# A change to a kernel

A Trainium2 kernel in Tile for eight cores. Each change is traced through the code before it is run; then its result is given, and at the end why.

## The reference

~~~python
import numpy as np
import jax
import jax.numpy as jnp
def _softmax(x, axis=-1):
    return jax.nn.softmax(x, axis=axis)
def _gelu(x):
    return jax.nn.gelu(x, approximate=True)
def _silu(x):
    return jax.nn.silu(x)
def _sigmoid(x):
    return jax.nn.sigmoid(x)
def _layernorm(x, axis=-1, eps=1e-05):
    m = jnp.mean(x, axis=axis, keepdims=True)
    v = jnp.var(x, axis=axis, keepdims=True)
    return (x - m) / jnp.sqrt(v + eps)
def _scatter_add(tgt, idx, src, axis=0):
    return tgt.at[idx].add(src)
def _segment_sum(src, seg, n):
    return jax.ops.segment_sum(src, seg, n)
kernel_name = 'mk_adaln_ffn_d1_seqx_r2_6b2e8a'
def setup_float32(seed: int=0):
    np.random.seed(seed)
    _w = jnp.asarray
    def _rec_inputs():
        import jax
        import jax.numpy as jnp
        _rk = jax.random.key(0)
        x = -0.000125 + 0.9999 * jax.random.normal(jax.random.fold_in(_rk, 1), (32, 128, 2048), jnp.float32)
        _lenS = 128 - jax.random.randint(jax.random.fold_in(_rk, 7), (32,), 0, max(1, 128 // 4) + 1, jnp.int32)
        _lenS2 = 128 - jax.random.randint(jax.random.fold_in(_rk, 8), (32,), 0, max(1, 128 // 4) + 1, jnp.int32)
        cond_128 = 0.0061147 + 1.02565 * jax.random.normal(jax.random.fold_in(_rk, 11), (32, 128), jnp.float32)
        return (x, cond_128)
    x, cond_128 = _rec_inputs()
    def _L0_cond_setup():
        import jax, jax.numpy as jnp
        import numpy as np
        K = 8
        T = 1.0
        D_EMBD = 128
        IN_C = 128
        OUT_C = 128
        BS = 32
        H = 2048
        HID = 128
        key = jax.random.key(0)
        ks = jax.random.split(key, 10)
        s = lambda fan_in: 1.0 / np.sqrt(fan_in)
        return {'x': jax.random.normal(ks[0], (BS, IN_C, H), dtype=jnp.float32), 'embedding': jax.random.normal(ks[1], (BS, D_EMBD), dtype=jnp.float32), 'W0': jax.random.normal(ks[2], (D_EMBD, HID), dtype=jnp.float32) * s(D_EMBD), 'b0': jnp.zeros((HID,), dtype=jnp.float32), 'W1': jax.random.normal(ks[3], (HID, HID), dtype=jnp.float32) * s(HID), 'b1': jnp.zeros((HID,), dtype=jnp.float32), 'W2': jax.random.normal(ks[4], (HID, K), dtype=jnp.float32) * s(HID), 'b2': jnp.zeros((K,), dtype=jnp.float32), 'weight': jax.random.normal(ks[5], (K, OUT_C, IN_C, 1), dtype=jnp.float32) * s(IN_C), 'bias_k': jax.random.normal(ks[6], (K, OUT_C), dtype=jnp.float32) * 0.1}
    _L0_cond_all = _L0_cond_setup()
    _L0_cond_in = {k: v for k, v in _L0_cond_all.items() if k in ('W0', 'b0', 'W1', 'b1', 'W2', 'b2', 'weight', 'bias_k')}
    del _L0_cond_all
    def _L0_ffn_setup():
        import jax, jax.numpy as jnp
        import numpy as np
        @jax.custom_vjp
        def ste_sign(w):
            return jnp.sign(w)
        def _ste_fwd(w):
            return (jnp.sign(w), w)
        def _ste_bwd(w, g):
            mask = ((w > -1) & (w < 1)).astype(g.dtype)
            return (g * mask,)
        ste_sign.defvjp(_ste_fwd, _ste_bwd)
        key = jax.random.key(0)
        k = jax.random.split(key, 6)
        B, S, H, O, E = (4, 1024, 2048, 2048, 8)
        return {'x': jax.random.normal(k[0], (B, S, H), dtype=jnp.float32), 'weight': jax.random.normal(k[1], (O, H), dtype=jnp.float32) * 0.02, 'bias': jax.random.normal(k[2], (O,), dtype=jnp.float32) * 0.02, 'gate_w': jax.random.normal(k[3], (E, H), dtype=jnp.float32) * 0.02, 'in_channel_scale': jax.random.normal(k[4], (E, H), dtype=jnp.float32), 'out_channel_scale': jax.random.normal(k[5], (E, O), dtype=jnp.float32)}
    _L0_ffn_all = _L0_ffn_setup()
    _L0_ffn_in = {k: v for k, v in _L0_ffn_all.items() if k in ('weight', 'bias', 'gate_w', 'in_channel_scale', 'out_channel_scale')}
    del _L0_ffn_all
    return {'x': x, 'cond_128': cond_128, 'L0_cond_W0': _L0_cond_in['W0'], 'L0_cond_b0': _L0_cond_in['b0'], 'L0_cond_W1': _L0_cond_in['W1'], 'L0_cond_b1': _L0_cond_in['b1'], 'L0_cond_W2': _L0_cond_in['W2'], 'L0_cond_b2': _L0_cond_in['b2'], 'L0_cond_weight': _L0_cond_in['weight'], 'L0_cond_bias_k': _L0_cond_in['bias_k'], 'L0_ffn_weight': _L0_ffn_in['weight'], 'L0_ffn_bias': _L0_ffn_in['bias'], 'L0_ffn_gate_w': _L0_ffn_in['gate_w'], 'L0_ffn_in_channel_scale': _L0_ffn_in['in_channel_scale'], 'L0_ffn_out_channel_scale': _L0_ffn_in['out_channel_scale']}
def reference_float32(x, cond_128, L0_cond_W0, L0_cond_b0, L0_cond_W1, L0_cond_b1, L0_cond_W2, L0_cond_b2, L0_cond_weight, L0_cond_bias_k, L0_ffn_weight, L0_ffn_bias, L0_ffn_gate_w, L0_ffn_in_channel_scale, L0_ffn_out_channel_scale):
    import jax
    import jax.numpy as jnp
    def _L0_cond_ref(x, embedding, W0, b0, W1, b1, W2, b2, weight, bias_k):
        import jax, jax.numpy as jnp
        import numpy as np
        K = 8
        T = 1.0
        D_EMBD = 128
        IN_C = 128
        OUT_C = 128
        BS = 32
        H = 2048
        HID = 128
        h = jax.nn.gelu(embedding @ W0 + b0, approximate=False)
        h = jax.nn.gelu(h @ W1 + b1, approximate=False)
        att = jax.nn.softmax((h @ W2 + b2) / T, axis=-1)
        agg_w = jnp.einsum('bk,koi->boi', att, weight[..., 0])
        agg_b = att @ bias_k
        out = jnp.einsum('boi,bih->boh', agg_w, x) + agg_b[:, :, None]
        return out
    def _L0_ffn_ref(x, weight, bias, gate_w, in_channel_scale, out_channel_scale):
        import jax, jax.numpy as jnp
        import numpy as np
        @jax.custom_vjp
        def ste_sign(w):
            return jnp.sign(w)
        def _ste_fwd(w):
            return (jnp.sign(w), w)
        def _ste_bwd(w, g):
            mask = ((w > -1) & (w < 1)).astype(g.dtype)
            return (g * mask,)
        ste_sign.defvjp(_ste_fwd, _ste_bwd)
        B, S, H = x.shape
        xf = x.reshape(-1, H)
        router_logits = xf @ gate_w.T
        routing = jax.nn.softmax(router_logits.astype(jnp.float32), axis=1).astype(x.dtype)
        in_scale = routing @ in_channel_scale
        out_scale = routing @ out_channel_scale
        wb = ste_sign(weight)
        out = xf * in_scale @ wb.T * out_scale + bias
        return out.reshape(B, S, -1)
    x = x + _L0_ffn_ref(_L0_cond_ref(x, cond_128, L0_cond_W0, L0_cond_b0, L0_cond_W1, L0_cond_b1, L0_cond_W2, L0_cond_b2, L0_cond_weight, L0_cond_bias_k), L0_ffn_weight, L0_ffn_bias, L0_ffn_gate_w, L0_ffn_in_channel_scale, L0_ffn_out_channel_scale)
    return x
_drawn_inputs = setup_float32
def setup_float32(seed=0):
    import zlib
    import numpy as np
    out = dict(_drawn_inputs(seed))
    spreads = {'L0_cond_b0': (0.0, 0.1), 'L0_cond_b1': (0.0, 0.1), 'L0_cond_b2': (0.0, 0.1)}
    factors = {'L0_ffn_bias': 6.988}
    for name, (base, spread) in spreads.items():
        noise = np.random.default_rng([zlib.crc32(name.encode()), seed]).standard_normal(out[name].shape)
        drawn = base * np.exp(spread * noise) if base else spread * noise
        out[name] = jnp.asarray(drawn.astype(out[name].dtype))
    for name, factor in factors.items():
        out[name] = (out[name] * factor).astype(out[name].dtype)
    return out
def setup_inputs():
    return {k: jnp.asarray(v).astype(jnp.bfloat16) for k, v in setup_float32(0).items()}
def reference(**inputs):
    out = reference_float32(**{k: v.astype(jnp.float32) for k, v in inputs.items()})
    return jax.tree.map(lambda v: v.astype(jnp.bfloat16), out)
~~~

## The kernel

This version passes the check below.

~~~python
import concourse.bass as bass
import concourse.tile as tile
from concourse import mybir
from concourse.masks import make_identity
from concourse.libnrt import PhysicalAddress
from concourse.kernels.custom_comms.operand import get_peer_info
from concourse.replica_groups import logical_to_physical_core_id
from contextlib import ExitStack
BF = mybir.dt.bfloat16
F32 = mybir.dt.float32
ACTF = mybir.ActivationFunctionType
ALU = mybir.AluOpType
AX = mybir.AxisListType
CORES = ("core_a", "core_b", "hbm")
def input_shard_spec():
    return {
        "x": (CORES, None, None),
        "cond_128": (CORES, None),
    }
def kernel(tc, ins, outs):
    nc = tc.nc
    out = outs[0].rearrange("b o h -> (b o) h")
    P = 128
    NB = 4
    H = 2048
    HC = H // P
    NJ = 4
    JW = 512
    SL = JW // 8
    E = 8
    NR = NJ * NB
    ND = 7
    G = 16
    x = ins["x"]
    W = ins["L0_ffn_weight"].rearrange("(j r q) h -> j r q h", j=NJ, r=8)
    PE, POOL = mybir.EngineType.PE, mybir.EngineType.Pool
    with ExitStack() as ctx:
        const = ctx.enter_context(tc.tile_pool(name="const", bufs=1))
        work = ctx.enter_context(tc.tile_pool(name="work", bufs=2))
        ps_z = ctx.enter_context(tc.tile_pool(name="ps_z", bufs=2, space=bass.MemoryType.PSUM))
        ps_s = ctx.enter_context(tc.tile_pool(name="ps_s", bufs=2, space=bass.MemoryType.PSUM))
        ps_m = ctx.enter_context(tc.tile_pool(name="ps_m", bufs=2, space=bass.MemoryType.PSUM))
        recv = const.tile([P, 7, NR - ND, JW], BF, name="recv")
        rx = nc.dram_tensor("rx_rounds", [7, ND, P, JW], BF)
        wt = const.tile([P, NJ, 8, HC * SL], BF, name="wt")
        wts = const.tile([P, NJ, HC, SL], BF, name="wts")
        cc = ctx.enter_context(tc.collective(replica_groups=[list(range(8))], sems=NJ + NR,
                                             shared_outs=[recv[:], rx[:], wt[:]]))
        sched = ExitStack()
        sched.enter_context(tc.manual_schedule(engines={PE, POOL}))
        def ctile(shape, dt, name):
            return const.tile(shape, dt, name=name)
        def column(v):
            return v.rearrange("(d o) -> d o", o=1)
        embT = ctile([P, NB], BF, "embT")
        W0 = ctile([P, P], BF, "W0")
        W1 = ctile([P, P], BF, "W1")
        W2 = ctile([P, E], BF, "W2")
        b01 = ctile([P, 2], BF, "b01")
        b01f = ctile([P, 2], F32, "b01f")
        warm = ctile([P, 2], F32, "warm")
        b2Pf = ctile([P, 1], F32, "b2Pf")
        b2 = ctile([P, E], BF, "b2")
        wkP = ctile([P, E, P], BF, "wkP")
        bkP = ctile([P, P], BF, "bkP")
        wn = ctile([P, H], BF, "wn")
        xs = [ctile([P, H], BF, f"x{b}") for b in range(NB)]
        fb = ctile([P, H], BF, "fb")
        sc = ctile([P, H], BF, "sc")
        ident = ctile([P, P], BF, "ident")
        ones = ctile([P, P], BF, "ones")
        nc.vector.memset(b01f[:], 0.0)
        nc.vector.memset(sc[:], 0.0)
        nc.vector.memset(bkP[:], 0.0)
        nc.vector.memset(ones[:], 1.0 / G)
        nc.sync.dma_start(out=embT[:], in_=ins["cond_128"].rearrange("b d -> d b"),
                          allow_slow_non_contiguous=True)
        nc.scalar.dma_start(out=W0[:], in_=ins["L0_cond_W0"][:, :])
        nc.sync.dma_start(out=b01[:, 0:1], in_=column(ins["L0_cond_b0"]), allow_slow_non_contiguous=True)
        nc.scalar.dma_start(out=W1[:], in_=ins["L0_cond_W1"][:, :])
        nc.scalar.activation(warm[:], b01f[:], ACTF.Gelu)
        nc.scalar.dma_start(out=b01[:, 1:2], in_=column(ins["L0_cond_b1"]), allow_slow_non_contiguous=True)
        nc.scalar.dma_start(out=W2[:], in_=ins["L0_cond_W2"][:, :])
        pid = nc.sync.partition_id()
        def load_w(j):
            k = j % 2
            nc.sync.dma_start(out=wn[k * SL:(k + 1) * SL, :],
                              in_=W[j, bass.ds(pid, 1), :, :].rearrange("r q h -> (r q) h"))
        load_w(0)
        nc.sync.dma_start(out=wkP[:], in_=ins["L0_cond_weight"].rearrange("k (g e) i u -> (k g) e (i u)", e=E))
        for hf in range(2):
            nc.sync.dma_start(out=xs[0][:, hf * 1024:(hf + 1) * 1024], in_=x[0, :, hf * 1024:(hf + 1) * 1024])
        load_w(1)
        make_identity(nc, ident[:])
        nc.gpsimd.dma_start(out=b2[:], in_=ins["L0_cond_b2"].rearrange("(o k) -> o k", o=1).broadcast_to([P, E]))
        nc.gpsimd.dma_start(out=bkP[:].rearrange("(k g) o -> k g o", g=G)[:, 0, :], in_=ins["L0_cond_bias_k"][:, :])
        nc.gpsimd.dma_start(out=sc[96:96 + E, :], in_=ins["L0_ffn_gate_w"][:, :])
        nc.gpsimd.dma_start(out=sc[0:E, :], in_=ins["L0_ffn_in_channel_scale"][:, :])
        nc.gpsimd.dma_start(out=sc[32:32 + E, :], in_=ins["L0_ffn_in_channel_scale"][:, :])
        nc.gpsimd.dma_start(out=sc[64:64 + E, :], in_=ins["L0_ffn_out_channel_scale"][:, :])
        rpad, rT, rTo = [], [], []
        for i in range(2):
            rpad.append(ctile([P, 4, 32], BF, f"rpad{i}"))
            nc.gpsimd.memset(rpad[i][:], 0.0)
        for b in range(NB):
            rT.append(ctile([P, P], BF, f"rT{b}"))
            rTo.append(ctile([P, P], BF, f"rTo{b}"))
            nc.gpsimd.memset(rTo[b][:], 0.0)
        nc.vector.tensor_copy(b01f[:], b01[:])
        W2r = ctile([P, E, G], BF, "W2r")
        nc.vector.tensor_copy(W2r[:], W2[:].unsqueeze(2).broadcast_to([P, E, G]))
        mask = ctile([P, G], BF, "mask")
        maskf = ctile([P, G], F32, "maskf")
        nc.vector.reduce_sum(maskf[:], ident[:].rearrange("p (k g) -> p g k", g=G), axis=AX.X)
        nc.vector.tensor_copy(mask[:], maskf[:])
        b2k = ctile([P, E], F32, "b2k")
        nc.vector.reduce_sum(b2k[:], ident[:].rearrange("p (k g) -> p k g", g=G), axis=AX.X)
        nc.vector.tensor_tensor(b2k[:], b2k[:], b2[:], ALU.mult)
        nc.vector.reduce_sum(b2Pf[:], b2k[:], axis=AX.X)
        def mtile(name):
            return ps_m.tile([P, 2, 512], F32, name=name, tag="m")
        def stile(name, shape, dt):
            return ps_s.tile(shape, dt, name=name, tag="s")
        h1p = mtile("h1p")
        nc.tensor.matmul(h1p[:, 0, 0:NB], W0[:], embT[:], start=True, stop=True)
        h1 = ctile([P, NB], BF, "h1")
        nc.scalar.activation(h1[:], h1p[:, 0, 0:NB], ACTF.Gelu, bias=b01f[:, 0:1])
        h2p = mtile("h2p")
        nc.tensor.matmul(h2p[:, 0, 0:NB], W1[:], h1[:], start=True, stop=True)
        h2 = ctile([P, NB], BF, "h2")
        nc.scalar.activation(h2[:], h2p[:, 0, 0:NB], ACTF.Gelu, bias=b01f[:, 1:2])
        attp = mtile("attp")
        for b in range(NB):
            nc.tensor.matmul(attp[:, 0, b * E:(b + 1) * E], h2[:, b:b + 1].broadcast_to([P, P]), W2[:],
                             start=True, stop=True)
        nc.tensor.matmul(attp[:, 1, 0:NB], W2r[:].rearrange("p k g -> p (k g)"), h2[:], start=True, stop=True)
        lg = ctile([P, NB, E], F32, "lg")
        nc.vector.tensor_tensor(lg[:], attp[:, 0, 0:NB * E].rearrange("p (b k) -> p b k", k=E),
                                b2[:].unsqueeze(1).broadcast_to([P, NB, E]), ALU.add)
        mx = ctile([P, NB], F32, "mx")
        nc.vector.reduce_max(mx[:], lg[:], axis=AX.X)
        lgT = ctile([P, NB], F32, "lgT")
        nc.vector.scalar_tensor_tensor(lgT[:], attp[:, 1, 0:NB], b2Pf[:, 0:1], mx[:], op0=ALU.add, op1=ALU.subtract)
        exT = ctile([P, NB], BF, "exT")
        nc.scalar.activation(exT[:], lgT[:], ACTF.Exp)
        sel = ctile([P, NB, G], BF, "sel")
        nc.vector.tensor_tensor(sel[:], mask[:].unsqueeze(1).broadcast_to([P, NB, G]),
                                exT[:].unsqueeze(2).broadcast_to([P, NB, G]), ALU.mult)
        def transpose_w(j):
            k = j % 2
            wp = stile("wp", [P, HC, SL], BF)
            for c in range(HC):
                nc.tensor.transpose(wp[:, c, :], wn[k * SL:(k + 1) * SL, c * P:(c + 1) * P],
                                    ident[k * SL:(k + 1) * SL, k * SL:(k + 1) * SL])
            nc.scalar.activation(wts[:, j], wp[:], ACTF.Sign)
        def gather_w(j):
            cc.remote_dma_broadcast_einops(wt[:, j], wts[:, j].rearrange("p c q -> p (c q)"),
                                           remote_sem=cc.sems[j], repeat="R p f -> S p R f")
            cc.wait_inc(cc.sems[j], 16, acquire=[wt[:, j]])
        transpose_w(0)
        gather_w(0)
        load_w(2)
        awp = stile("awp", [P, E, NB * G], F32)
        for e in range(E):
            nc.tensor.matmul(awp[:, e, :], wkP[:, e, :], sel[:].rearrange("p b g -> p (b g)"), start=True, stop=True)
        smp = mtile("smp")
        nc.tensor.matmul(smp[:, 0, 0:NB], ones[:], exT[:], start=True, stop=True)
        rs = ctile([P, NB], F32, "rs")
        nc.vector.reciprocal(rs[:], smp[:, 0, 0:NB])
        aws = []
        for b in range(NB):
            aw = ctile([P, P], BF, f"aw{b}")
            nc.vector.tensor_scalar(aw[:].rearrange("p (g e) -> p e g", e=E),
                                    awp[:].rearrange("p e (b g) -> p e b g", g=G)[:, :, b, :],
                                    rs[:, b:b + 1], None, op0=ALU.mult)
            aws.append(aw)
        att = ctile([P, NB], BF, "att")
        nc.vector.tensor_tensor(att[:], exT[:], rs[:], ALU.mult)
        abp = mtile("abp")
        for b in range(NB):
            nc.tensor.matmul(abp[:, 0, b * P:(b + 1) * P], att[:, b:b + 1].broadcast_to([P, P]), bkP[:],
                             start=True, stop=True)
        ab = ctile([P, NB, P], F32, "ab")
        nc.scalar.copy(ab[:].rearrange("p b t -> p (b t)"), abp[:, 0, :])
        def gate_t():
            gTp = stile("gTp", [P, HC * E], BF)
            for c in range(HC):
                nc.tensor.transpose(gTp[:, c * E:(c + 1) * E], sc[96:96 + E, c * P:(c + 1) * P],
                                    ident[96:96 + E, 96:96 + E])
            nc.vector.tensor_copy(gT[:].rearrange("p c e -> p (c e)"), gTp[:])
        gT = ctile([P, HC, E], BF, "gT")
        us = [ctile([P, HC, P], BF, f"yT{b}") for b in range(NB)]
        def y_part(b):
            yT = us[b]
            yps = [mtile("yp"), mtile("yp")]
            for q in (0, 2, 1, 3):
                yp = yps[q // 2][:, q % 2, :]
                biased = q >= 2
                if biased:
                    nc.tensor.matmul(yp, att[:, b:b + 1].broadcast_to([P, P]),
                                     bkP[:].unsqueeze(1).broadcast_to([P, 4, P]),
                                     start=True, stop=False, skip_group_check=True)
                for c4 in range(4):
                    c = q * 4 + c4
                    nc.tensor.matmul(yp[:, c4 * P:(c4 + 1) * P], xs[b][:, c * P:(c + 1) * P], aws[b][:],
                                     start=not biased, stop=True, skip_group_check=True)
                dst = yT[:, q * 4:(q + 1) * 4, :]
                src = yp.rearrange("p (c t) -> p c t", t=P)
                if biased:
                    nc.scalar.copy(dst, src)
                else:
                    nc.vector.tensor_tensor(dst, src, ab[:, b, :].unsqueeze(1).broadcast_to([P, 4, P]), ALU.add)
        def route_part(b):
            yT = us[b]
            lp = stile("lp", [P, E], F32)
            order = [q * 4 + c4 for q in (0, 2, 1, 3) for c4 in range(4)]
            for n, c in enumerate(order):
                nc.tensor.matmul(lp[:], yT[:, c, :], gT[:, c, :], start=(n == 0), stop=(n == HC - 1))
            nm = work.tile([P, 1], F32, name="nm")
            nc.vector.tensor_reduce(nm[:], lp[:], axis=AX.X, op=ALU.max, negate=True)
            re = work.tile([P, E], F32, name="re")
            rsum = work.tile([P, 1], F32, name="rsum")
            nc.scalar.activation(re[:], lp[:], ACTF.Exp, bias=nm[:, 0:1], accum_out=rsum[:, 0:1])
            rrec = work.tile([P, 1], F32, name="rrec")
            nc.vector.reciprocal(rrec[:], rsum[:])
            rp = rpad[b % 2]
            nc.vector.tensor_scalar(rp[:, :, 0:E], re[:].unsqueeze(1).broadcast_to([P, 4, E]), rrec[:, 0:1], None,
                                    op0=ALU.mult)
        def u_part(b):
            yT = us[b]
            rTp = stile("rTp", [P, P], BF)
            nc.tensor.transpose(rTp[:], rpad[b % 2][:].rearrange("p a b -> p (a b)"), ident[:])
            nc.vector.tensor_copy(rT[b][:], rTp[:])
            nc.vector.tensor_copy(rTo[b][64:64 + E, :], rTp[64:64 + E, :])
            for hf in range(2):
                sp = mtile("sp")
                for c4 in range(4):
                    for g in range(2):
                        c = hf * 8 + g * 4 + c4
                        nc.tensor.matmul(sp[:, g, c4 * P:(c4 + 1) * P],
                                         sc[32 * g:32 * g + E, c * P:(c + 1) * P], rT[b][32 * g:32 * g + E, :],
                                         start=True, stop=True)
                for g in range(2):
                    cs = slice(hf * 8 + g * 4, hf * 8 + g * 4 + 4)
                    nc.vector.tensor_tensor(yT[:, cs, :], yT[:, cs, :],
                                            sp[:, g, :].rearrange("p (c t) -> p c t", t=P), ALU.mult)
        zst = []
        def main(j, t):
            op = stile("op", [P, JW], F32)
            nc.tensor.matmul(op[:], rTo[t][:], sc[:, j * JW:(j + 1) * JW], start=True, stop=True)
            osb = work.tile([P, JW], BF, name="osb")
            nc.scalar.copy(osb[:], op[:])
            zo = xs[t][:, j * JW:(j + 1) * JW]
            nc.vector.tensor_tensor(zo, zo, fb[:, j * JW:(j + 1) * JW], ALU.add)
            zp = ps_z.tile([P, 512], F32, name="zp", tag="z")
            wv = wt[:, j].rearrange("p r (c q) -> p c r q", q=SL)
            for c in range(HC):
                nc.tensor.matmul(zp[:].rearrange("p (r q) -> p r q", q=SL), us[t][:, c, :], wv[:, c],
                                 start=(c == 0), stop=(c == HC - 1))
            zm = work.tile([P, JW], BF, name="zm")
            nc.vector.tensor_tensor(zm[:], zp[:], osb[:], ALU.mult)
            nc.vector.tensor_tensor(zo, zm[:], zo, ALU.add)
            zst.append((j, t, zo))
        y_part(0)
        gate_t()
        route_part(0)
        transpose_w(1)
        nc.gpsimd.dma_start(out=xs[1][:], in_=x[1])
        gather_w(1)
        load_w(3)
        u_part(0)
        nc.gpsimd.dma_start(out=fb[:], in_=ins["L0_ffn_bias"].rearrange("(o k) -> o k", o=1).broadcast_to([P, H]))
        for b in range(2, NB):
            nc.gpsimd.dma_start(out=xs[b][:], in_=x[b])
        transpose_w(2)
        gather_w(2)
        main(0, 0)
        y_part(1)
        transpose_w(3)
        gather_w(3)
        route_part(1)
        main(1, 0)
        u_part(1)
        main(0, 1)
        y_part(2)
        route_part(2)
        main(1, 1)
        u_part(2)
        main(0, 2)
        y_part(3)
        route_part(3)
        main(1, 2)
        u_part(3)
        main(0, 3)
        main(1, 3)
        for j in (2, 3):
            for t in range(NB):
                main(j, t)
        sched.close()
        for arm in tc.SwitchCoreId([mybir.EngineType.Pool, mybir.EngineType.SP], n=128):
            me = arm.logical % 8
            base = arm.logical - me
            at = lambda r: PhysicalAddress.from_phys(
                logical_to_physical_core_id(base + r, arm.node_id_4), node_id=arm.node_id_4)
            def slot(r, s):
                return rx[s, r] if r < ND else recv[:, s, r - ND, :]
            if me != 0:
                peer = get_peer_info(arm.pa, at(0))
                for r in range(NR):
                    cc.remote_dma(slot(r, me - 1), zst[r][2], remote_sem=cc.sems[NJ + r],
                                  pid=peer.peer_pid, routing_id=peer.peer_routing_id,
                                  dma_engine_mask=peer.peer_dma_mask)
            else:
                cc.wait_entry_barrier(synchronizes=[recv[:], rx[:]])
                tot = sum(get_peer_info(at(s), arm.pa).peer_dma_mask.bit_count() for s in range(1, 8))
                for r in range(NR):
                    j, t, zo = zst[r]
                    cols = slice(j * JW, (j + 1) * JW)
                    nc.sync.dma_start(out=out[t * P:(t + 1) * P, cols], in_=zo)
                    o4 = out.rearrange("(s t p) h -> s t p h", s=8, p=P)[1:8, t, :, cols]
                    if r < ND:
                        src = rx[:, r]
                        cc.wait_inc(cc.sems[NJ + r], tot, acquire=[src])
                        nc.sync.dma_start(out=o4, in_=src)
                    else:
                        src = recv[:, :, r - ND, :]
                        cc.wait_inc(cc.sems[NJ + r], tot, acquire=[src])
                        nc.sync.dma_start(out=o4.rearrange("s p h -> p s h"), in_=src)
~~~

## The check

Each version is built for the chip and then run in the instruction-level simulator with its race detector on. The run must end, and the outputs must be finite and agree with the reference within bounds. A version can fail by a data race, a semaphore race, a deadlock, NaN or inf, wrong values, a read of memory that it has not written, or a refusal by the build. The simulator fills memory that was never written with NaN and refuses most reads of bytes that still belong to an earlier tile. Tile gives a tile its slot at its first write; tiles of one tag take their slots in the order in which the code first writes them, while other ready work may be reordered; a deadlock over slots is found when the kernel is built.

## Change 1, to the kernel above

~~~diff
--- before.py
+++ after.py
@@ -31,23 +31,24 @@
     NR = NJ * NB
     ND = 7
     G = 16
+    HH = HC // 2
     x = ins["x"]
     W = ins["L0_ffn_weight"].rearrange("(j r q) h -> j r q h", j=NJ, r=8)
-    PE, POOL = mybir.EngineType.PE, mybir.EngineType.Pool
+    PE, POOL, ACT = mybir.EngineType.PE, mybir.EngineType.Pool, mybir.EngineType.Activation
     with ExitStack() as ctx:
         const = ctx.enter_context(tc.tile_pool(name="const", bufs=1))
         work = ctx.enter_context(tc.tile_pool(name="work", bufs=2))
         ps_z = ctx.enter_context(tc.tile_pool(name="ps_z", bufs=2, space=bass.MemoryType.PSUM))
         ps_s = ctx.enter_context(tc.tile_pool(name="ps_s", bufs=2, space=bass.MemoryType.PSUM))
-        ps_m = ctx.enter_context(tc.tile_pool(name="ps_m", bufs=2, space=bass.MemoryType.PSUM))
+        ps_m = ctx.enter_context(tc.tile_pool(name="ps_m", bufs=4, space=bass.MemoryType.PSUM))
         recv = const.tile([P, 7, NR - ND, JW], BF, name="recv")
         rx = nc.dram_tensor("rx_rounds", [7, ND, P, JW], BF)
-        wt = const.tile([P, NJ, 8, HC * SL], BF, name="wt")
+        wt = const.tile([P, NJ, 2, 8, HH * SL], BF, name="wt")
         wts = const.tile([P, NJ, HC, SL], BF, name="wts")
-        cc = ctx.enter_context(tc.collective(replica_groups=[list(range(8))], sems=NJ + NR,
+        cc = ctx.enter_context(tc.collective(replica_groups=[list(range(8))], sems=2 * NJ + NR,
                                              shared_outs=[recv[:], rx[:], wt[:]]))
         sched = ExitStack()
-        sched.enter_context(tc.manual_schedule(engines={PE, POOL}))
+        sched.enter_context(tc.manual_schedule(engines={PE, POOL, ACT}))
         def ctile(shape, dt, name):
             return const.tile(shape, dt, name=name)
         def column(v):
@@ -57,7 +58,9 @@
         W1 = ctile([P, P], BF, "W1")
         W2 = ctile([P, E], BF, "W2")
         b01 = ctile([P, 2], BF, "b01")
-        b01f = ctile([P, 2], F32, "b01f")
+        b0f = ctile([P, 1], F32, "b0f")
+        b1f = ctile([P, 1], F32, "b1f")
+        zero = ctile([P, 1], F32, "zero")
         warm = ctile([P, 2], F32, "warm")
         b2Pf = ctile([P, 1], F32, "b2Pf")
         b2 = ctile([P, E], BF, "b2")
@@ -69,7 +72,7 @@
         sc = ctile([P, H], BF, "sc")
         ident = ctile([P, P], BF, "ident")
         ones = ctile([P, P], BF, "ones")
-        nc.vector.memset(b01f[:], 0.0)
+        nc.vector.memset(zero[:], 0.0)
         nc.vector.memset(sc[:], 0.0)
         nc.vector.memset(bkP[:], 0.0)
         nc.vector.memset(ones[:], 1.0 / G)
@@ -78,20 +81,20 @@
         nc.scalar.dma_start(out=W0[:], in_=ins["L0_cond_W0"][:, :])
         nc.sync.dma_start(out=b01[:, 0:1], in_=column(ins["L0_cond_b0"]), allow_slow_non_contiguous=True)
         nc.scalar.dma_start(out=W1[:], in_=ins["L0_cond_W1"][:, :])
-        nc.scalar.activation(warm[:], b01f[:], ACTF.Gelu)
+        nc.scalar.activation(warm[:, 0:1], zero[:], ACTF.Gelu)
         nc.scalar.dma_start(out=b01[:, 1:2], in_=column(ins["L0_cond_b1"]), allow_slow_non_contiguous=True)
-        nc.scalar.dma_start(out=W2[:], in_=ins["L0_cond_W2"][:, :])
         pid = nc.sync.partition_id()
-        def load_w(j):
+        def load_w(j, eng, pid):
             k = j % 2
-            nc.sync.dma_start(out=wn[k * SL:(k + 1) * SL, :],
-                              in_=W[j, bass.ds(pid, 1), :, :].rearrange("r q h -> (r q) h"))
-        load_w(0)
+            eng.dma_start(out=wn[k * SL:(k + 1) * SL, :],
+                          in_=W[j, bass.ds(pid, 1), :, :].rearrange("r q h -> (r q) h"))
+        load_w(0, nc.sync, pid)
         nc.sync.dma_start(out=wkP[:], in_=ins["L0_cond_weight"].rearrange("k (g e) i u -> (k g) e (i u)", e=E))
         for hf in range(2):
             nc.sync.dma_start(out=xs[0][:, hf * 1024:(hf + 1) * 1024], in_=x[0, :, hf * 1024:(hf + 1) * 1024])
-        load_w(1)
+        nc.sync.dma_start(out=xs[1][:], in_=x[1])
         make_identity(nc, ident[:])
+        nc.gpsimd.dma_start(out=W2[:], in_=ins["L0_cond_W2"][:, :])
         nc.gpsimd.dma_start(out=b2[:], in_=ins["L0_cond_b2"].rearrange("(o k) -> o k", o=1).broadcast_to([P, E]))
         nc.gpsimd.dma_start(out=bkP[:].rearrange("(k g) o -> k g o", g=G)[:, 0, :], in_=ins["L0_cond_bias_k"][:, :])
         nc.gpsimd.dma_start(out=sc[96:96 + E, :], in_=ins["L0_ffn_gate_w"][:, :])
@@ -106,7 +109,9 @@
             rT.append(ctile([P, P], BF, f"rT{b}"))
             rTo.append(ctile([P, P], BF, f"rTo{b}"))
             nc.gpsimd.memset(rTo[b][:], 0.0)
-        nc.vector.tensor_copy(b01f[:], b01[:])
+        pid_p = nc.gpsimd.partition_id()
+        nc.vector.tensor_copy(b0f[:], b01[:, 0:1])
+        nc.vector.tensor_copy(b1f[:], b01[:, 1:2])
         W2r = ctile([P, E, G], BF, "W2r")
         nc.vector.tensor_copy(W2r[:], W2[:].unsqueeze(2).broadcast_to([P, E, G]))
         mask = ctile([P, G], BF, "mask")
@@ -118,29 +123,31 @@
         nc.vector.tensor_tensor(b2k[:], b2k[:], b2[:], ALU.mult)
         nc.vector.reduce_sum(b2Pf[:], b2k[:], axis=AX.X)
         def mtile(name):
-            return ps_m.tile([P, 2, 512], F32, name=name, tag="m")
+            return ps_m.tile([P, 512], F32, name=name, tag="m")
         def stile(name, shape, dt):
             return ps_s.tile(shape, dt, name=name, tag="s")
         h1p = mtile("h1p")
-        nc.tensor.matmul(h1p[:, 0, 0:NB], W0[:], embT[:], start=True, stop=True)
+        nc.tensor.matmul(h1p[:, 0:NB], W0[:], embT[:], start=True, stop=True)
         h1 = ctile([P, NB], BF, "h1")
-        nc.scalar.activation(h1[:], h1p[:, 0, 0:NB], ACTF.Gelu, bias=b01f[:, 0:1])
+        nc.scalar.activation(h1[:], h1p[:, 0:NB], ACTF.Gelu, bias=b0f[:, 0:1])
         h2p = mtile("h2p")
-        nc.tensor.matmul(h2p[:, 0, 0:NB], W1[:], h1[:], start=True, stop=True)
+        nc.tensor.matmul(h2p[:, 0:NB], W1[:], h1[:], start=True, stop=True)
         h2 = ctile([P, NB], BF, "h2")
-        nc.scalar.activation(h2[:], h2p[:, 0, 0:NB], ACTF.Gelu, bias=b01f[:, 1:2])
+        nc.scalar.activation(h2[:], h2p[:, 0:NB], ACTF.Gelu, bias=b1f[:, 0:1])
+        nc.scalar.activation(warm[:, 1:2], zero[:], ACTF.Exp)
         attp = mtile("attp")
+        lgTp = mtile("lgTp")
         for b in range(NB):
-            nc.tensor.matmul(attp[:, 0, b * E:(b + 1) * E], h2[:, b:b + 1].broadcast_to([P, P]), W2[:],
+            nc.tensor.matmul(attp[:, b * E:(b + 1) * E], h2[:, b:b + 1].broadcast_to([P, P]), W2[:],
                              start=True, stop=True)
-        nc.tensor.matmul(attp[:, 1, 0:NB], W2r[:].rearrange("p k g -> p (k g)"), h2[:], start=True, stop=True)
+        nc.tensor.matmul(lgTp[:, 0:NB], W2r[:].rearrange("p k g -> p (k g)"), h2[:], start=True, stop=True)
         lg = ctile([P, NB, E], F32, "lg")
-        nc.vector.tensor_tensor(lg[:], attp[:, 0, 0:NB * E].rearrange("p (b k) -> p b k", k=E),
+        nc.vector.tensor_tensor(lg[:], attp[:, 0:NB * E].rearrange("p (b k) -> p b k", k=E),
                                 b2[:].unsqueeze(1).broadcast_to([P, NB, E]), ALU.add)
         mx = ctile([P, NB], F32, "mx")
         nc.vector.reduce_max(mx[:], lg[:], axis=AX.X)
         lgT = ctile([P, NB], F32, "lgT")
-        nc.vector.scalar_tensor_tensor(lgT[:], attp[:, 1, 0:NB], b2Pf[:, 0:1], mx[:], op0=ALU.add, op1=ALU.subtract)
+        nc.vector.scalar_tensor_tensor(lgT[:], lgTp[:, 0:NB], b2Pf[:, 0:1], mx[:], op0=ALU.add, op1=ALU.subtract)
         exT = ctile([P, NB], BF, "exT")
         nc.scalar.activation(exT[:], lgT[:], ACTF.Exp)
         sel = ctile([P, NB, G], BF, "sel")
@@ -152,36 +159,42 @@
             for c in range(HC):
                 nc.tensor.transpose(wp[:, c, :], wn[k * SL:(k + 1) * SL, c * P:(c + 1) * P],
                                     ident[k * SL:(k + 1) * SL, k * SL:(k + 1) * SL])
-            nc.scalar.activation(wts[:, j], wp[:], ACTF.Sign)
-        def gather_w(j):
-            cc.remote_dma_broadcast_einops(wt[:, j], wts[:, j].rearrange("p c q -> p (c q)"),
-                                           remote_sem=cc.sems[j], repeat="R p f -> S p R f")
-            cc.wait_inc(cc.sems[j], 16, acquire=[wt[:, j]])
+            for hh in range(2):
+                cs = slice(hh * HH, (hh + 1) * HH)
+                nc.scalar.activation(wts[:, j, cs, :], wp[:, cs, :], ACTF.Sign)
+        def gather_w(j, hh):
+            sem = cc.sems[2 * j + hh]
+            cc.remote_dma_broadcast_einops(wt[:, j, hh], wts[:, j, hh * HH:(hh + 1) * HH, :].rearrange("p c q -> p (c q)"),
+                                           remote_sem=sem, repeat="R p f -> S p R f")
+            cc.wait_inc(sem, 16, acquire=[wt[:, j, hh]])
         transpose_w(0)
-        gather_w(0)
-        load_w(2)
+        gather_w(0, 0)
+        load_w(1, nc.gpsimd, pid_p)
+        gather_w(0, 1)
+        nc.gpsimd.dma_start(out=xs[2][:], in_=x[2])
+        nc.gpsimd.dma_start(out=fb[:], in_=ins["L0_ffn_bias"].rearrange("(o k) -> o k", o=1).broadcast_to([P, H]))
+        smp = mtile("smp")
+        nc.tensor.matmul(smp[:, 0:NB], ones[:], exT[:], start=True, stop=True)
+        rs = ctile([P, NB], F32, "rs")
+        nc.vector.reciprocal(rs[:], smp[:, 0:NB])
         awp = stile("awp", [P, E, NB * G], F32)
         for e in range(E):
             nc.tensor.matmul(awp[:, e, :], wkP[:, e, :], sel[:].rearrange("p b g -> p (b g)"), start=True, stop=True)
-        smp = mtile("smp")
-        nc.tensor.matmul(smp[:, 0, 0:NB], ones[:], exT[:], start=True, stop=True)
-        rs = ctile([P, NB], F32, "rs")
-        nc.vector.reciprocal(rs[:], smp[:, 0, 0:NB])
-        aws = []
-        for b in range(NB):
-            aw = ctile([P, P], BF, f"aw{b}")
-            nc.vector.tensor_scalar(aw[:].rearrange("p (g e) -> p e g", e=E),
+        aws = [ctile([P, P], BF, f"aw{b}") for b in range(NB)]
+        def agg_evac(b):
+            nc.vector.tensor_scalar(aws[b][:].rearrange("p (g e) -> p e g", e=E),
                                     awp[:].rearrange("p e (b g) -> p e b g", g=G)[:, :, b, :],
                                     rs[:, b:b + 1], None, op0=ALU.mult)
-            aws.append(aw)
+        agg_evac(0)
         att = ctile([P, NB], BF, "att")
         nc.vector.tensor_tensor(att[:], exT[:], rs[:], ALU.mult)
-        abp = mtile("abp")
+        for b in range(1, NB):
+            agg_evac(b)
+        abp = stile("abp", [P, NB, P], F32)
         for b in range(NB):
-            nc.tensor.matmul(abp[:, 0, b * P:(b + 1) * P], att[:, b:b + 1].broadcast_to([P, P]), bkP[:],
-                             start=True, stop=True)
+            nc.tensor.matmul(abp[:, b, :], att[:, b:b + 1].broadcast_to([P, P]), bkP[:], start=True, stop=True)
         ab = ctile([P, NB, P], F32, "ab")
-        nc.scalar.copy(ab[:].rearrange("p b t -> p (b t)"), abp[:, 0, :])
+        nc.scalar.copy(ab[:], abp[:])
         def gate_t():
             gTp = stile("gTp", [P, HC * E], BF)
             for c in range(HC):
@@ -192,20 +205,19 @@
         us = [ctile([P, HC, P], BF, f"yT{b}") for b in range(NB)]
         def y_part(b):
             yT = us[b]
-            yps = [mtile("yp"), mtile("yp")]
             for q in (0, 2, 1, 3):
-                yp = yps[q // 2][:, q % 2, :]
+                yp = mtile("yp")
                 biased = q >= 2
-                if biased:
-                    nc.tensor.matmul(yp, att[:, b:b + 1].broadcast_to([P, P]),
-                                     bkP[:].unsqueeze(1).broadcast_to([P, 4, P]),
-                                     start=True, stop=False, skip_group_check=True)
                 for c4 in range(4):
                     c = q * 4 + c4
                     nc.tensor.matmul(yp[:, c4 * P:(c4 + 1) * P], xs[b][:, c * P:(c + 1) * P], aws[b][:],
-                                     start=not biased, stop=True, skip_group_check=True)
+                                     start=True, stop=not biased, skip_group_check=True)
+                if biased:
+                    nc.tensor.matmul(yp[:], att[:, b:b + 1].broadcast_to([P, P]),
+                                     bkP[:].unsqueeze(1).broadcast_to([P, 4, P]),
+                                     start=False, stop=True, skip_group_check=True)
                 dst = yT[:, q * 4:(q + 1) * 4, :]
-                src = yp.rearrange("p (c t) -> p c t", t=P)
+                src = yp[:].rearrange("p (c t) -> p c t", t=P)
                 if biased:
                     nc.scalar.copy(dst, src)
                 else:
@@ -233,17 +245,17 @@
             nc.vector.tensor_copy(rT[b][:], rTp[:])
             nc.vector.tensor_copy(rTo[b][64:64 + E, :], rTp[64:64 + E, :])
             for hf in range(2):
-                sp = mtile("sp")
+                sp = [mtile("sp"), mtile("sp")]
                 for c4 in range(4):
                     for g in range(2):
                         c = hf * 8 + g * 4 + c4
-                        nc.tensor.matmul(sp[:, g, c4 * P:(c4 + 1) * P],
+                        nc.tensor.matmul(sp[g][:, c4 * P:(c4 + 1) * P],
                                          sc[32 * g:32 * g + E, c * P:(c + 1) * P], rT[b][32 * g:32 * g + E, :],
                                          start=True, stop=True)
                 for g in range(2):
                     cs = slice(hf * 8 + g * 4, hf * 8 + g * 4 + 4)
                     nc.vector.tensor_tensor(yT[:, cs, :], yT[:, cs, :],
-                                            sp[:, g, :].rearrange("p (c t) -> p c t", t=P), ALU.mult)
+                                            sp[g][:].rearrange("p (c t) -> p c t", t=P), ALU.mult)
         zst = []
         def main(j, t):
             op = stile("op", [P, JW], F32)
@@ -253,44 +265,45 @@
             zo = xs[t][:, j * JW:(j + 1) * JW]
             nc.vector.tensor_tensor(zo, zo, fb[:, j * JW:(j + 1) * JW], ALU.add)
             zp = ps_z.tile([P, 512], F32, name="zp", tag="z")
-            wv = wt[:, j].rearrange("p r (c q) -> p c r q", q=SL)
+            wv = wt[:, j].rearrange("p h r (c q) -> p h c r q", q=SL)
             for c in range(HC):
-                nc.tensor.matmul(zp[:].rearrange("p (r q) -> p r q", q=SL), us[t][:, c, :], wv[:, c],
+                nc.tensor.matmul(zp[:].rearrange("p (r q) -> p r q", q=SL), us[t][:, c, :], wv[:, c // HH, c % HH],
                                  start=(c == 0), stop=(c == HC - 1))
             zm = work.tile([P, JW], BF, name="zm")
             nc.vector.tensor_tensor(zm[:], zp[:], osb[:], ALU.mult)
             nc.vector.tensor_tensor(zo, zm[:], zo, ALU.add)
             zst.append((j, t, zo))
+        gate_t()
         y_part(0)
-        gate_t()
         route_part(0)
+        y_part(1)
+        u_part(0)
+        route_part(1)
         transpose_w(1)
-        nc.gpsimd.dma_start(out=xs[1][:], in_=x[1])
-        gather_w(1)
-        load_w(3)
-        u_part(0)
-        nc.gpsimd.dma_start(out=fb[:], in_=ins["L0_ffn_bias"].rearrange("(o k) -> o k", o=1).broadcast_to([P, H]))
-        for b in range(2, NB):
-            nc.gpsimd.dma_start(out=xs[b][:], in_=x[b])
+        main(0, 0)
+        gather_w(1, 0)
+        load_w(2, nc.gpsimd, pid_p)
+        gather_w(1, 1)
+        nc.gpsimd.dma_start(out=xs[3][:], in_=x[3])
+        load_w(3, nc.gpsimd, pid_p)
+        u_part(1)
+        y_part(2)
+        main(0, 1)
+        route_part(2)
+        u_part(2)
         transpose_w(2)
-        gather_w(2)
-        main(0, 0)
-        y_part(1)
-        transpose_w(3)
-        gather_w(3)
-        route_part(1)
-        main(1, 0)
-        u_part(1)
-        main(0, 1)
-        y_part(2)
-        route_part(2)
-        main(1, 1)
-        u_part(2)
+        gather_w(2, 0)
+        gather_w(2, 1)
         main(0, 2)
         y_part(3)
+        transpose_w(3)
+        gather_w(3, 0)
+        gather_w(3, 1)
+        main(1, 0)
         route_part(3)
+        u_part(3)
+        main(1, 1)
         main(1, 2)
-        u_part(3)
         main(0, 3)
         main(1, 3)
         for j in (2, 3):
@@ -307,7 +320,7 @@
             if me != 0:
                 peer = get_peer_info(arm.pa, at(0))
                 for r in range(NR):
-                    cc.remote_dma(slot(r, me - 1), zst[r][2], remote_sem=cc.sems[NJ + r],
+                    cc.remote_dma(slot(r, me - 1), zst[r][2], remote_sem=cc.sems[2 * NJ + r],
                                   pid=peer.peer_pid, routing_id=peer.peer_routing_id,
                                   dma_engine_mask=peer.peer_dma_mask)
             else:
@@ -320,9 +333,9 @@
                     o4 = out.rearrange("(s t p) h -> s t p h", s=8, p=P)[1:8, t, :, cols]
                     if r < ND:
                         src = rx[:, r]
-                        cc.wait_inc(cc.sems[NJ + r], tot, acquire=[src])
+                        cc.wait_inc(cc.sems[2 * NJ + r], tot, acquire=[src])
                         nc.sync.dma_start(out=o4, in_=src)
                     else:
                         src = recv[:, :, r - ND, :]
-                        cc.wait_inc(cc.sems[NJ + r], tot, acquire=[src])
+                        cc.wait_inc(cc.sems[2 * NJ + r], tot, acquire=[src])
                         nc.sync.dma_start(out=o4.rearrange("s p h -> p s h"), in_=src)
~~~

### Trace

1. The diff, hunk by hunk.
 - Header: `HH = 8`; `ps_m` goes to `bufs=4`; `wt` becomes `[P, NJ, 2, 8, HH*SL]`; `sems=2*NJ+NR`; ACT joins the manual schedule.
 - Biases: `b01f` splits into `b0f`, `b1f`, `zero`; `warm` is written in two columns.
 - Loads: `load_w` takes an engine and a pid; W2 moves to the Pool queue; `xs[1]` moves to sync; `load_w(1)` moves behind `gather_w(0, 0)`.
 - `mtile` shrinks to `[P, 512]`; `lgTp` gets its own tile.
 - `transpose_w` signs in two halves; `gather_w` sends halves on `cc.sems[2*j+hh]`.
 - `smp` comes before `awp`; `abp` moves to tag "s".
 - `y_part`: one tile per q; the bias matmul moves behind the four data matmuls, with start/stop flags changed.
 - `u_part`: two `sp` tiles per half. `main`: `wv[:, c // HH, c % HH]`.
 - The schedule is reordered; the output semaphores shift to `2 * NJ + r`.

2. PSUM space. An "m" tile is 512 × 4 = 2048 bytes, one bank; four slots take 4 banks. `ps_s` has two tiles of at most 2048 bytes (`wp` 16×64×2, `awp` 8×64×4, `abp` 4×128×4), so 2 banks, and `ps_z` takes 2. The total is 8 of 8 banks, and it fits. SBUF grows by a few words per partition only; `wt` stays 4×2×8×512×2 = 65536 bytes.

3. Semaphore indices. Gathers use 2j+hh, so 0 to 7; rounds use 8+r, so 8 to 23; `sems` is 8+16 = 24. No index is shared, and sender and receiver both use `2 * NJ + r`. Each half has its own semaphore with its own wait of 16. How many increments one broadcast makes sits inside the collective helper and is not printed; the number of senders and receivers is unchanged.

4. Does `wv` still match what the gather writes? The source is `wts[:, j, hh*8:(hh+1)*8, :]` flattened to `[P, 512]`, placed in `wt[:, j, hh]` as `[P, 8, 512]`. The view "p h r (c q) -> p h c r q" with q=64 gives c=8. For c=0 the index is (0,0); for c=9 it is (1,1); for c=15 it is (1,7). Each yields `[P, 8, 64]`, matching `zp`. Each half is acquired by its own wait, so the mapping holds.

5. Who writes `wn` before each transpose? `load_w(0)` fills rows 0:64, read by `transpose_w(0)`. `load_w(1, nc.gpsimd, pid_p)` fills 64:128, and `pid_p` is taken earlier on Pool. `load_w(2)` is traced after `transpose_w(0)` and `load_w(3)` after `transpose_w(1)`, so both are write-after-read pairs that Tile tracks. Each load precedes its transpose in the code.

6. New names. `zero` is memset before both `warm` activations. `b0f` and `b1f` are copied from `b01` columns, both loaded. `W2` is loaded on Pool before `W2r` copies it. `xs[1]`, `xs[2]`, `xs[3]` are loaded ahead of `y_part(1)`, `y_part(2)`, `y_part(3)`. `fb` is loaded before `main(0, 0)`. `gT` is allocated above the call of `gate_t()`.

7. Can the fixed PE, ACT and Pool orders close a cycle? The "s" sequence begins wp0, awp, abp, gTp, lp0, lp1's predecessor rTp0, lp1, wp1, op.
 - `abp` reuses wp0's slot, freed by the two Sign activations; those follow `exT` on ACT, whose inputs `attp` and `lgTp` are earlier on PE.
 - gTp reuses awp's slot, freed by four `agg_evac` calls on VectorE.
 - lp0 reuses abp's slot, freed by the `ab` copy, which follows Sign on ACT.
 - rTp0 follows gTp's copy, lp1 follows route 0's Exp, wp1 follows the rT copies.
 The "m" slots: smp reuses h1p's, then yp tiles reuse h2p, attp, lgTp, smp, each with an earlier consumer. On Pool, each gather's send depends on earlier transposes, their Sign activations, loads and, through the fixed PE order, arrivals of earlier gathers, all of them earlier in the code on every core, so no cross-core cycle appears.

8. Reordered parts and shared tiles. `rpad[0]` is written by route 0, read by `u_part(0)`, then rewritten by route 2, much later. `rpad[1]`: route 1, `u_part(1)`, then route 3. `main(0, t)` updates `xs[t]` only after `y_part(t)`. The calls of `main` number 8 + 8 = 16 and every core builds the same `zst`, so the rounds agree.

9. `y_part` at q=2, which is biased. The lines now are `start=True, stop=not biased` for c4 = 0..3, then `nc.tensor.matmul(yp[:], att..., bkP..., start=False, stop=True, ...)`. Question: are the written-bits of all 512 columns set when the bias matmul arrives? `yp` is one 2 KiB bank, and every matmul covers 128 partitions.
 - c4=0: start clears the bank's bits, writes columns 0:128, sets their bits.
 - c4=1: start clears the whole bank again, columns 0:128 included; bits are then set on 128:256 only.
 - c4=2: bits on 256:384 only.
 - c4=3: bits on 384:512 only.
 The Trainium skill's page "PSUM — Partial Sum Buffer" states that a first matmul clears the bits, not the data, over the whole 2 KiB bank on the quadrants it writes, and that a later matmul without that flag overwrites where the bit is clear.

10. Consequence. The bias matmul adds only on columns 384:512. On 0:384 it overwrites the data product with `agg_b` alone. In the version before, the bias matmul came first with start over all 512 columns, and the data matmuls accumulated onto set bits; that order is gone. `skip_group_check=True` is on both calls, so the group check named there is skipped. The unbiased q = 0 and 1 have no later accumulating matmul and stay right.

11. Size. For q = 2 and 3, chunks 8, 9, 10 and 12, 13, 14 lose the mixed x term: 6 of 16 hidden chunks, for every b on every core. These feed the router logits and the 2048-long sign product, so z is off by a large share of its own size. Everything stays finite: the overwritten columns hold a real bias value, and nothing unwritten is read.

12. Weighing. Steps 2 to 8 find no build refusal, cycle, race or unwritten read that the printed lines show. The fault of steps 9 and 10 is certain on every schedule, because PE order is fixed. The forecast is a run that ends with finite but wrong outputs.

Verdict before the run: it gives wrong values (chance of passing: 4 in 100).

### Result

The version gave wrong values.

~~~text
AssertionError: relative error 6.016734e-01 > 2e-2
assert 0.6016734092631068 < 0.02
~~~

## Trying a fix

Steps 9 and 10 found this fault. The message's relative error 0.6016734 against the bound 2e-2 fits columns 0:384 of `yp` holding only the bias for q = 2 and 3. The repair must clear the written-bits once per biased bank, at c4 = 0.

~~~diff
--- before.py
+++ after.py
@@ -212,5 +212,5 @@
                     c = q * 4 + c4
                     nc.tensor.matmul(yp[:, c4 * P:(c4 + 1) * P], xs[b][:, c * P:(c + 1) * P], aws[b][:],
-                                     start=True, stop=not biased, skip_group_check=True)
+                                     start=(c4 == 0 or not biased), stop=not biased, skip_group_check=True)
                 if biased:
                     nc.tensor.matmul(yp[:], att[:, b:b + 1].broadcast_to([P, P]),
~~~

Only c4 = 0 now clears the biased bank. The next three data matmuls find clear bits on their own columns, overwrite and set them, so the bias matmul adds on all 512 columns. The unbiased tiles keep their flags. No tile, semaphore, slot or order changes, so no new space or deadlock risk arises. The remaining risk is a second value fault hidden behind the large error; the traced mappings of `wt` and `xs` show none. Chance of passing: 93 in 100.

The patched version passed the check.

The pass confirms that flag bits were the only fault the check could find; the patched version was not run on a chip. The patch cures the fault, keeps the bias matmul behind the data matmuls and gives up nothing. "The repair must clear the written-bits once per biased bank, at c4 = 0" is too strong: the kernel before the change cleared them in a bias matmul placed first.

## Why change 1 failed

The Trainium skill's PSUM page gives the deciding rule: the first flag clears the written-bits, not the data, of the whole bank on the quadrants written, and a later matmul without it overwrites where the bit is clear. Before the change, the bias matmul set all 512 bits first and the data matmuls cleared none. A chip would be harmed too: the page describes this as measured trn2 behaviour, wrong numbers with no error.

The trace in hindsight. The forecast was right, by the real cause; step 9 decided it with the bit-by-bit walk, and step 10 drew the overwrite from it. Recounted: 6 of 16 chunks, 8 of 8 PSUM banks, 24 semaphores and 16 rounds all hold. Step 3 left the increments per broadcast open; each of the 8 senders adds 2, 16 per half, which matches each wait. The patched version passed with the same gathers, pools and schedule, so the check found no fault in what steps 2 to 8 closed.

To carry over. When a matmul with `start=False` follows several `start=True` matmuls on disjoint column slices of one bank and the same quadrants, walk the written-bits after each one: only the last slice's bits are still set, and on the other columns the `start=False` matmul overwrites instead of adding.
